# A change to a kernel

A Trainium2 kernel in raw Bass. Each change is traced through the code before it is run; then its result is given, and at the end why.

## The inputs

From the reference program:

~~~python
kernel_name = 'mk_seq_postln_d1_jaxref_r8_9094c1'
~~~

The reference program's inputs, by name, type and shape:

~~~text
L0_attn_x: float32 [2, 512, 512]
L0_attn_in_proj_w: float32 [18560, 512]
L0_attn_conv_w: float32 [10240, 1, 4]
L0_attn_conv_b: float32 [10240]
L0_attn_dt_bias: float32 [128]
L0_attn_A_log: float32 [128]
L0_attn_D: float32 [128]
L0_attn_norm_w: float32 [8192]
L0_attn_out_proj_w: float32 [512, 8192]
L0_ffn_lora_A: float32 [8, 16, 512]
L0_ffn_lora_B: float32 [8, 512, 16]
L0_ffn_W: float32 [512, 512]
L0_ffn_bias: float32 [512]
L0_ffn_lora_weights: float32 [8]
~~~

## The kernel

This version passes the check below. Parts that the changes do not touch are left out, as marked.

~~~python
import concourse.bass as bass
from concourse import mybir
from contextlib import ExitStack
F32 = mybir.dt.float32
F32R = mybir.dt.float32r
ALU = mybir.AluOpType
ACT = mybir.ActivationFunctionType
AX = mybir.AxisListType
P = 128
BATCH, SEQ, HID = 2, 512, 512
TOK = BATCH * SEQ
KC = HID // P
HEADS, HD, NST, GROUPS, TAPS = 128, 64, 128, 8, 4
INTER = HEADS * HD
CHUNKS = TOK // P
CPB = CHUNKS // BATCH
UNITS = 2 * GROUPS
UH = HEADS // UNITS
UT = UH * HD // P
GW = INTER // GROUPS
EPS = 1e-5
TILE_GATE, TILE_HS, TILE_B, TILE_C, TILE_DT = 0, INTER // P, 2 * INTER // P, 2 * INTER // P + GROUPS, 2 * INTER // P + 2 * GROUPS
WORK = [
# ... lines 24 to 29 left out
FIRST = [("DT", 0, (0, 1)), ("B", 0, (0, 1)), ("G0", 0, (0,)), ("C", 0, (0, 1)), ("G0", 1, (0,)), ("H", 0, (0, 1)),
         ("G0", 2, (0,)), ("H", 1, (0, 1)), ("G0", 3, (0,)), ("H", 2, (0, 1)), ("H", 3, (0, 1))]
class Tile:
    def __init__(self, kind, j, batches, n, item, e):
        self.kind, self.j, self.batches, self.n, self.item, self.e = kind, j, batches, n, item, e
def _tiles(work, e):
    out, n, item = [], 0, 0
    for step_e, chunk, (kind, j, batches) in work:
        out.append((step_e, chunk, Tile(kind, j, batches, n, item, step_e)))
        n, item = n + 1, item + len(batches)
    return out, n, item
_pro, PRE_TILES, PRE_ITEMS = _tiles([(1, 7, w) for w in FIRST], 1)
PROLOGUE = [t for _, _, t in _pro]
_all, GRP_TILES, GRP_ITEMS = _tiles([(e, c, w) for e in range(2) for c in range(8) for w in WORK[e][c]], 0)
STEP_TILES = [[[t for te, tc, t in _all if (te, tc) == (e, c)] for c in range(8)] for e in range(2)]
LOOP_TILES = [t for _, _, t in _all]
BANKS = 3
assert PRE_ITEMS % BANKS == 0 and GRP_ITEMS % BANKS == 0 and GRP_TILES % 2 == 0
WO_LOADS = {STEP_TILES[0][4][0].n: (0, 1, (0, 1, 2, 3)), STEP_TILES[1][4][0].n: (1, 0, (0, 1)), 2: (0, 0, (2, 3))}
def wait(eng, sem, value):
    if not (isinstance(value, int) and value <= 0):
        eng.wait_ge(sem, value)
def bcast(ap, at, n):
    dims = [list(d) for d in ap.ap]
    return bass.AP(tensor=ap.tensor, offset=ap.offset, ap=dims[:at] + [[0, n]] + dims[at:])
def mixer_ffn_kernel(nc, x_t, x_tok, w_t, unit_chan, group_chan, dt_bias, a_log, wo_t,
                     ffn_w, lora_a, lora_b, lora_w, ffn_bias, eye, upper, out):
    ctx = ExitStack()
    with ctx:
        def sb(name, shape, dt=F32):
            return ctx.enter_context(nc.sbuf_tensor(name, shape, dt))
        def sem(name):
            return ctx.enter_context(nc.semaphore(name))
        def pair(name):
            return [sem(f"{name}{i}") for i in range(2)]
        acum_d = nc.dram_tensor("acum_d", (HEADS, TOK), F32, kind="Internal").ap()
        eacum_d = nc.dram_tensor("eacum_d", (HEADS, TOK), F32, kind="Internal").ap()
        elast_d = nc.dram_tensor("elast_d", (HEADS, CHUNKS), F32, kind="Internal").ap()
        tok_d = nc.dram_tensor("tok_d", (P, UNITS, 3 * CHUNKS * UH), F32, kind="Internal").ap()
# ... lines 69 to 73 left out
        cT = sb("cT", [P, TOK])
        b_tok = sb("b_tok", [P, CHUNKS, NST])
        cb = sb("cb", [P, CHUNKS, P])
        raw = sb("raw", [P, 2, 512])
        wo_raw = sb("wo_raw", [P, 2, HID])
# ... lines 79 to 88 left out
        state = sb("state", [P, UH, HD])
        acc = sb("acc", [P, CHUNKS, HID])
        half = sb("half", [P, CHUNKS, HID])
        sqs = sb("sqs", [P, CHUNKS, P])
        sqt = sb("sqt", [P, P])
        tok = sb("tok", [P, 2, 3, CHUNKS, UH])
        elast = sb("elast", [P, 2, UH, CHUNKS])
        uch = sb("uch", [P, 2, UT * (TAPS + 1) + 2 * UT])
        gch = sb("gch", [P, 2, TAPS + 1])
        ident, tri = sb("ident", [P, P]), sb("tri", [P, P])
        ones = sb("ones", [P, 1])
        var, rs = sb("var", [P, CHUNKS]), sb("rs", [P, CHUNKS])
        minus_half = sb("minus_half", [P, 1])
        small = sb("small", [P, 4])
# ... lines 103 to 106 left out
        lw = sb("lw", [P, 1])
        conv_w = lambda uslot, j, k: uch[:, uslot, (TAPS + 1) * j + k:(TAPS + 1) * j + k + 1]
        d_skip = lambda uslot: uch[:, uslot, UT * (TAPS + 1):UT * (TAPS + 1) + UT]
        norm_w = lambda uslot, j: uch[:, uslot, UT * (TAPS + 2) + j:UT * (TAPS + 2) + j + 1]
        proj = [ctx.enter_context(nc.psum_tensor(f"proj{i}", [P, SEQ], F32)) for i in range(BANKS)]
        p_hid = ctx.enter_context(nc.psum_tensor("p_hid", [P, UH, HD], F32))
        p_yd = ctx.enter_context(nc.psum_tensor("p_yd", [P, UT, P], F32))
        p_st = ctx.enter_context(nc.psum_tensor("p_st", [P, 512], F32))
        p_out = ctx.enter_context(nc.psum_tensor("p_out", [P, HID], F32))
        p_misc = ctx.enter_context(nc.psum_tensor("p_misc", [P, 512], F32))
# ... lines 117 to 124 left out
        proj_free = [sem(f"proj_free{i}") for i in range(BANKS)]
        tap3_done, tap2_done, tap1_done = sem("tap3_done"), sem("tap2_done"), sem("tap1_done")
        hs_ready, b_ready, c_ready = sem("hs_ready"), sem("b_ready"), sem("c_ready")
        hid_ready, xdt_ready, xd_ready = sem("hid_ready"), sem("xdt_ready"), sem("xd_ready")
        cb_ready, cb_taken = sem("cb_ready"), sem("cb_taken")
        seg_ready, clamped, exp_ready, mix_ready = sem("seg_ready"), sem("clamped"), sem("exp_ready"), sem("mix_ready")
        yoff_ready, yoff_scaled = sem("yoff_ready"), sem("yoff_scaled")
        yd_ready, dskip_done, dh_ready, y_ready = sem("yd_ready"), sem("dskip_done"), sem("dh_ready"), sem("y_ready")
        gated, ghi_ready, glo_ready, sq_ready, sqs_ready = sem("gated"), sem("ghi_ready"), sem("glo_ready"), sem("sq_ready"), sem("sqs_ready")
        sqt_ready = sem("sqt_ready")
        st_ready, state_decayed, state_ready = sem("st_ready"), sem("state_decayed"), sem("state_ready")
        out_ready, half_saved, out_summed, out_added = sem("out_ready"), sem("half_saved"), sem("out_summed"), sem("out_added")
        var_ready, var_taken, rs_ready = sem("var_ready"), sem("var_taken"), sem("rs_ready")
        dve_pre, act_pre, pe_pre, pool_pre = sem("dve_pre"), sem("act_pre"), sem("pe_pre"), sem("pool_pre")
        acum_stored, toks_stored = sem("acum_stored"), sem("toks_stored")
        scanned, tok_laid, tok_here = sem("scanned"), sem("tok_laid"), sem("tok_here")
        bn_done, ln_stats, ln_rstd, ln_done = pair("bn_done"), pair("ln_stats"), pair("ln_rstd"), pair("ln_done")
        ln_shifted = sem("ln_shifted")
        ffn_loaded, coef_ready, stored = sem("ffn_loaded"), sem("coef_ready"), sem("stored")
        ln_turned, yt_copied, lora_mid, lora_copied, ffn_out, ffn_sum, biased = (
            sem("ln_turned"), sem("yt_copied"), sem("lora_mid"), sem("lora_copied"), sem("ffn_out"), sem("ffn_sum"),
            sem("biased"))
        sc = [hs[:, 1, k, :] for k in range(UT)] + [half[:, 2 * k:2 * k + 2, :].rearrange("p a b -> p (a b)") for k in range(4)]
        x_raw = hs[:, 0, :, :]
        tok_all = acc[:].rearrange("p a b -> p (a b)")[:, 0:3 * CHUNKS * HEADS].rearrange(
            "p (u q c h) -> p u q c h", u=UNITS, q=3, c=CHUNKS)
        ffn_ops = hs[:, 0, :, :].rearrange("p a b -> p (a b)")
        ffn_w_sb = ffn_ops[:, 0:KC * HID].rearrange("p (k n) -> p k n", k=KC)
        lora_a_sb = ffn_ops[:, KC * HID:KC * HID + KC * P].rearrange("p (k n) -> p k n", k=KC)
        lora_b_sb = ffn_ops[:, (KC + 1) * HID:(KC + 2) * HID]
        bias_sb = ffn_ops[:, (KC + 2) * HID:(KC + 3) * HID]
        yT = lambda t: raw[:, t % 2, :].rearrange("p (k l) -> p k l", k=KC)
        midT = lambda t: wo_raw[:, t % 2, 0:P]
        G = GROUPS - 1
        FFN_BANK = lambda t: proj[1][:] if t < CPB or t % 2 == 0 else p_st[:]
        block = ctx.enter_context(nc.Block())
        def step(g, e, c):
            return g * 16 + (8 * e + c)
        def carried(g, e, c):
            return g * 12 + (6 * e + 3 * (c // CPB) + c % CPB)
        def updates(g, e, c):
            return g * 12 + (6 * e + 3 * (c // CPB) + min(c % CPB + 1, 3))
        def decays(g, e, c):
            return g * 8 + (4 * e + 2 * (c // CPB) + min(c % CPB, 2))
        def after(e, c):
            return (0, e, c + 1) if c < 7 else ((0, 1, 0) if e == 0 else (1, 0, 0))
        def tile_n(g, t):
            return t.n if g is None else g * GRP_TILES + (PRE_TILES + t.n)
        def item_n(g, t, i):
            return t.item + i if g is None else g * GRP_ITEMS + (PRE_ITEMS + t.item + i)
        def bank(t, i):
            return (t.item + i) % BANKS
        def bank_use(g, t, i):
            k = (t.item + i) // BANKS + 1
            return k if g is None else g * (GRP_ITEMS // BANKS) + (PRE_ITEMS // BANKS + k)
        def conv_n(g, t, i):
            if g is None:
                return sum(2 for s in PROLOGUE if s.kind in "BCH" and s.n < t.n) + i + 1
            before = sum(2 for s in LOOP_TILES if s.kind in "BCH" and s.n < t.n)
            return g * (2 * (2 * UT + 2)) + (2 * (UT + 2) + before + i + 1)
        def unit_of(g, t):
            if g is None:
                return 0
            return 2 * g + (t.e if t.kind == "G1" else t.e + 1)
        def uslot_of(t):
            return t.e if t.kind == "G1" else 1 - t.e
        def wslot(g, t):
            return (t.n if g is None else PRE_TILES + t.n) % 2
        def tiles_of(e, c, last):
            return [t for t in STEP_TILES[e][c] if not (last and e == 1 and t.kind != "G1")]
        def split_after(e, c, i, last):
            n = STEP_TILES[e][c][i].n + 2
            off, t = divmod(n, GRP_TILES)
            t = LOOP_TILES[t]
            if last and (off or (t.e == 1 and t.kind != "G1")):
                return None
            return off, t
        def groups(eng, body):
            body(0, False)
            with eng.Fori(1, GROUPS - 1) as g:
                body(g, False)
            body(GROUPS - 1, True)
        def raw_round(g, t):
            return t.n // 2 + 1 if g is None else g * (GRP_TILES // 2) + ((PRE_TILES + t.n) // 2 + 1)
        def wo_src(j):
            return wo_raw[:, j, :] if j < 2 else c_new[:, (j - 2) * HID:(j - 1) * HID]
        def chan_count(g, t):
            if g is None:
                return 16
            return 48 * g + (32 if t.e == 0 else 80)
        def free_w(eng, g, t):
            seq = PROLOGUE if g is None else LOOP_TILES
            k = t.n - 2
            if k >= 0:
                eng.wait_ge(proj_ready, item_n(g, seq[k], len(seq[k].batches) - 1) + 1)
            elif g is not None:
                if isinstance(g, int) and g == 0:
                    p = PROLOGUE[k]
                    eng.wait_ge(proj_ready, item_n(None, p, len(p.batches) - 1) + 1)
                else:
                    p = LOOP_TILES[k]
                    eng.wait_ge(proj_ready, item_n(g - 1, p, len(p.batches) - 1) + 1)
        def load_unit(q, u, slot):
            q.dma_start(tok[:, slot].rearrange("p a b c -> p (a b c)"),
                         tok_d[:, bass.ds(u, 1), :].rearrange("p o n -> p (o n)")).then_inc(unit_loaded[slot], 16)
            load_elast(q, u, slot)
        def load_elast(q, u, slot):
            src = elast_d[bass.ds(u * UH, UH), :].rearrange("a b -> (a b)")
            q.dma_start(elast[:, slot].rearrange("p a b -> p (a b)"),
                         bass.AP(tensor=src.tensor, offset=src.offset, ap=[[0, P], [1, UH * CHUNKS]])).then_inc(unit_loaded[slot], 16)
        def load_channels(q, u, slot):
            q.dma_start(uch[:, slot, :], unit_chan[bass.ds(u, 1)].rearrange("o p n -> p (o n)")).then_inc(unit_loaded[slot], 16)
        def load_group(q, g):
            q.dma_start(gch[:].rearrange("p a b -> p (a b)"),
                         group_chan[bass.ds(g, 1)].rearrange("o p n -> p (o n)")).then_inc(group_loaded, 16)
        def load_decay(q, g, e, c):
            wait(q, yd_ready, step(g, e, c) - 1)
            src = acum_d[bass.ds((2 * g + e) * UH, UH), c * P:(c + 1) * P]
            q.dma_start(decay[:, c % 2], bass.AP(tensor=src.tensor, offset=src.offset,
                                                  ap=[[0, P], [TOK, UH], [1, P]])).then_inc(decay_loaded[c % 2], 16)
        def load_eac(q, g, e, c):
            slot = (carried(0, e, c) - 1) % 2
            wait(q, dh_ready, step(g, e, c) - 1)
            for h2 in range(2):
                src = eacum_d[bass.ds((2 * g + e) * UH + h2, 1), c * P:(c + 1) * P]
                q.dma_start(eac[h2 * HD:(h2 + 1) * HD, slot],
                             bass.AP(tensor=src.tensor, offset=src.offset,
                                     ap=[[0, HD], [2 * TOK, UT], [1, P]])).then_inc(eac_loaded[slot], 16)
        @block.sync
        def _(sp):
            def load_w(g, t):
                n = tile_n(g, t) - 1
                if g is None and t.n < 2:
                    n = 0
                wait(sp, w_hi_ready, n)
                wait(sp, w_lo_ready, n)
                sp.dma_start(raw[:, wslot(g, t), :], w_src(g, t)).then_inc(raw_loaded[wslot(g, t)], 16)
            def load_wo(g, e, j):
                n = (2 * g + (e - 1)) * UT + (j + 1)
                wait(sp, wo_hi_ready, n)
                wait(sp, wo_lo_ready, n)
                sp.dma_start(wo_src(j), wo_t[bass.ds((2 * g + e) * UT + j, 1)].rearrange("o p n -> p (o n)")
                             ).then_inc(wo_loaded[j], 16)
            def w_src(g, t):
                if t.kind == "DT":
                    at = TILE_DT
                elif t.kind in "BC":
                    at = {"B": TILE_B, "C": TILE_C}[t.kind] + (0 if g is None else g + 1)
                else:
                    at = (TILE_HS if t.kind == "H" else TILE_GATE) + unit_of(g, t) * UT + t.j
                return w_t[bass.ds(at, 1)].rearrange("o p n -> p (o n)")
# ... lines 276 to 295 left out
            with nc.allow_non_contiguous_dma(reason="one column per chunk, once"):
                sp.dma_start(elast_d.rearrange("h (c o) -> h c o", o=1),
                             sc[3].rearrange("p (c l) -> p c l", c=CHUNKS)[:, :, P - 1:P]).then_inc(acum_stored, 16)
            load_w(0, LOOP_TILES[0])
            sp.wait_ge(tok_laid, 6)
# ... lines 301 to 311 left out
            def body(g, last):
                for e in range(2):
                    for c in range(8):
                        for t in STEP_TILES[e][c]:
                            first = isinstance(g, int) and g == 0 and t.n < 2
                            if t in tiles_of(e, c, last) and not first:
                                load_w(g, t)
                            if t.n in WO_LOADS:
                                off, we, js = WO_LOADS[t.n]
                                if not (last and off):
                                    for j in js:
                                        load_wo(g + off, we, j)
            groups(sp, body)
            sp.wait_ge(gated, step(GROUPS - 1, 1, 0))
            for dst, src in ((ffn_w_sb, ffn_w), (lora_a_sb, lora_a), (lora_b_sb, lora_b),
                             (bias_sb, bass.AP(tensor=ffn_bias.tensor, offset=0, ap=[[0, P], [1, HID]])),
                             (lw[:], lora_w)):
                sp.dma_start(dst, src).then_inc(ffn_loaded, 16)
            for t in range(CHUNKS):
                sp.wait_ge(ln_done[1], t + 1)
                sp.dma_start(out[t], acc[:, t, :]).then_inc(stored, 16)
            sp.wait_ge(stored, 16 * CHUNKS)
        @block.tensor
        def _(pe):
            def project(g, t):
                n = tile_n(g, t)
                ws = wslot(g, t)
                pe.wait_ge(w_hi_ready, n + 1)
                pe.wait_ge(w_lo_ready, n + 1)
                for i, b in enumerate(t.batches):
                    dst = proj[bank(t, i)]
                    wait(pe, proj_free[bank(t, i)], bank_use(g, t, i) - 1)
                    cols = slice(b * SEQ, (b + 1) * SEQ)
                    for k in range(KC):
                        if t.kind == "DT" and i == 0:
                            pe.wait_ge(x_lo_ready, k + 1)
                        nc.tensor.matmul(dst[:], w_hi[:, ws, k, :], x_hi[:, k, cols], start=(k == 0), stop=False)
                        nc.tensor.matmul(dst[:], w_hi[:, ws, k, :], x_lo[:, k, cols], start=False, stop=False)
                        mm = nc.tensor.matmul(dst[:], w_lo[:, ws, k, :], x_hi[:, k, cols], start=False, stop=(k == KC - 1))
                    mm.then_inc(proj_ready, 1)
            def front(g, e, c):
                u = 2 * g + e
                wait(pe, xdt_ready, step(g, e, c))
                if c == 0 or c == CPB:
                    pe.wait_ge(hs_ready, 8 * u + 8)
                for j in range(UT):
                    mm = nc.tensor.transpose(p_hid[:, 2 * j:2 * j + 2, :].rearrange("p a b -> p (a b)"),
                                             hs[:, e, j, c * P:(c + 1) * P], ident[:])
                mm.then_inc(hid_ready, 1)
                if e == 0:
                    if c % CPB == 0:
                        pe.wait_ge(b_ready, 2 * g + 2)
                        pe.wait_ge(c_ready, 2 * g + 2)
                    wait(pe, cb_taken, 8 * g + c)
                    wait(pe, var_taken, 8 * g - 2 + min(c, 2))
                    cols = slice(c * P, (c + 1) * P)
                    nc.tensor.matmul(p_misc[:, 0:P], bT[:, cols], cT[:, cols], start=True, stop=True)
                    nc.tensor.transpose(p_misc[:, P:2 * P], bT[:, cols], ident[:]).then_inc(cb_ready, 1)
            def project_out(g, e, c, last=False):
                s = step(g, e, c)
                if c == 0:
                    pe.wait_ge(wo_hi_ready, (2 * g + e + 1) * UT)
                    pe.wait_ge(wo_lo_ready, (2 * g + e + 1) * UT)
                pe.wait_ge(ghi_ready, s + 1)
                pe.wait_ge(glo_ready, s + 1)
                if e == 0:
                    if c == 0:
                        wait(pe, out_summed, 8 * g)
                    else:
                        pe.wait_ge(half_saved, 8 * g + c)
                else:
                    if c == 0:
                        pe.wait_ge(half_saved, 8 * g + 8)
                    else:
                        pe.wait_ge(out_summed, 8 * g + c)
                sl = c % 2
                for j in range(UT):
                    nc.tensor.matmul(p_out[:], g_hi[:, sl, j, :], wo_hi[:, j, :], start=(j == 0), stop=False)
                    nc.tensor.matmul(p_out[:], g_hi[:, sl, j, :], wo_lo[:, j, :], start=False, stop=False)
                    mm = nc.tensor.matmul(p_out[:], g_lo[:, sl, j, :], wo_hi[:, j, :], start=False, stop=(j == UT - 1))
                mm.then_inc(out_ready, 1)
                if e == 1:
                    pe.wait_ge(sqs_ready, s + 1)
                    pe.wait_ge(cb_taken, 8 * g + (8 if c < 6 or last else c + 3))
                    wait(pe, var_taken, 8 * g + c)
                    nc.tensor.matmul(p_misc[:, 2 * P:2 * P + 1], sqs[:, c, :], ones[:], start=True, stop=True).then_inc(var_ready, 1)
            def to_tokens(n, src):
                banks = [p_hid[:].rearrange("p a b -> p (a b)"), p_yd[:].rearrange("p a b -> p (a b)")]
                for h in range(2):
                    wait(pe, tok_laid, n + h - 1)
                    for i in range(4):
                        mm = nc.tensor.transpose(banks[h][:, i * P:(i + 1) * P], src[:, (4 * h + i) * P:(4 * h + i + 1) * P], ident[:])
                    mm.then_inc(pe_pre, 1)
            def turn(t):
                pe.wait_ge(ln_done[0], t + 1)
                wait(pe, yt_copied, t)
                if t == 0:
                    for tile in LOOP_TILES:
                        if tile.kind == "G1" and tile.e == 1:
                            pe.wait_ge(proj_free[bank(tile, 0)], bank_use(G, tile, 0))
                for k in range(KC):
                    mm = nc.tensor.transpose(proj[0][:, k * P:(k + 1) * P], acc[:, t, k * P:(k + 1) * P], ident[:])
                mm.then_inc(ln_turned, 1)
            def lora_down(t):
                pe.wait_ge(ffn_loaded, 80)
                pe.wait_ge(yt_copied, t + 1)
                wait(pe, lora_copied, t)
                for k in range(KC):
                    mm = nc.tensor.matmul(proj[2][:, 0:P], lora_a_sb[:, k, :], yT(t)[:, k, :],
                                          start=(k == 0), stop=(k == KC - 1))
                mm.then_inc(lora_mid, 1)
            def ffn(t):
                if t == CPB + 1:
                    pe.wait_ge(yoff_scaled, carried(G, 1, 7))
                wait(pe, ffn_sum, t if t <= CPB else t - 1)
                for k in range(KC):
                    nc.tensor.matmul(FFN_BANK(t), yT(t)[:, k, :], ffn_w_sb[:, k, :], start=(k == 0), stop=False)
                pe.wait_ge(lora_copied, t + 1)
                pe.wait_ge(coef_ready, 1)
                nc.tensor.matmul(FFN_BANK(t), midT(t), lora_b_sb, start=False, stop=True).then_inc(ffn_out, 1)
            for t in PROLOGUE[:6]:
                project(None, t)
            pe.wait_ge(cst_loaded, 64)
            pe.wait_ge(dve_pre, 5)
            to_tokens(0, sc[0])
            for t in PROLOGUE[6:8]:
                project(None, t)
            pe.wait_ge(scanned, 1)
            to_tokens(2, sc[2])
            pe.wait_ge(act_pre, 5)
            to_tokens(4, sc[4])
            for t in PROLOGUE[8:]:
                project(None, t)
            pe.wait_ge(tok_laid, 6)
            pe.wait_ge(pool_pre, 1)
            def body(g, last):
                for e in range(2):
                    for c in range(8):
                        s = step(g, e, c)
                        todo = list(tiles_of(e, c, last))
                        if c % CPB:
                            pe.wait_ge(state_ready, updates(g, e, c - 1))
                            for j in range(UT):
                                mm = nc.tensor.matmul(p_st[:, j * P:(j + 1) * P],
                                                      state[:, 2 * j:2 * j + 2, :].rearrange("p a b -> p (a b)"),
                                                      cT[:, c * P:(c + 1) * P], start=True, stop=True)
                            mm.then_inc(yoff_ready, 1)
                        ffn_step = last and e == 1
                        if todo:
                            project(g, todo.pop(0))
                        if isinstance(g, int) and s == 0:
                            front(0, 0, 0)
                        pe.wait_ge(xdt_ready, s + 1)
                        pe.wait_ge(mix_ready, s + 1)
                        wait(pe, y_ready, s)
                        for h in range(UH):
                            mm = nc.tensor.matmul(p_yd[(h % 2) * HD:(h % 2 + 1) * HD, h // 2, :],
                                                  xdt[:, c % 2, h, :], decay[:, c % 2, h, :], start=True, stop=True)
                        mm.then_inc(yd_ready, 1)
                        if c % CPB != CPB - 1:
                            pe.wait_ge(xd_ready, updates(g, e, c))
                            wait(pe, yoff_scaled, carried(g, e, c))
                            nc.tensor.matmul(p_st[:], b_tok[:, c, :], xd[:].rearrange("p a b -> p (a b)"),
                                             start=True, stop=True).then_inc(st_ready, 1)
                        off, ne, ncn = after(e, c)
                        if not (last and off):
                            front(g + off, ne, ncn)
                        if ffn_step and c >= 4:
                            ffn(c - 4)
                        if ffn_step and c >= 3:
                            turn(c - 3)
                        if c == 1:
                            for t in todo:
                                project(g, t)
                            todo = []
                        if c:
                            project_out(g, e, c - 1, last)
                        elif e:
                            project_out(g, 0, 7)
                        elif not (isinstance(g, int) and g == 0):
                            project_out(g - 1, 1, 7)
                        for t in todo:
                            project(g, t)
                        if ffn_step and c >= 3:
                            lora_down(c - 3)
            groups(pe, body)
            project_out(G, 1, 7, True)
            turn(5)
            ffn(4)
            lora_down(5)
            turn(6)
            ffn(5)
            lora_down(6)
            turn(7)
            ffn(6)
            lora_down(7)
            ffn(7)
        @block.scalar
        def _(act):
            def split_hi(g, t):
                s = wslot(g, t)
                act.wait_ge(raw_loaded[s], 16 * raw_round(g, t))
                free_w(act, g, t)
                nc.scalar.activation(w_hi[:, s].rearrange("p a b -> p (a b)"), raw[:, s, :], ACT.Copy).then_inc(w_hi_ready, 1)
            def drain_proj(g, t):
                for i, b in enumerate(t.batches):
                    act.wait_ge(proj_ready, item_n(g, t, i) + 1)
                    src = proj[bank(t, i)][:]
                    u, us = unit_of(g, t), uslot_of(t)
                    cols = slice(b * SEQ, (b + 1) * SEQ)
                    if t.kind in ("G0", "G1"):
                        wait(act, gated, 8 * u if t.kind == "G1" else 8 * u - 4)
                        nc.scalar.activation(gate[:, b, t.j, :], src, ACT.Silu).then_inc(proj_free[bank(t, i)], 1)
                        continue
                    if t.kind == "H":
                        wait(act, gated, 8 * u - 8)
                        dst, w, bias = hs[:, us, t.j, cols], conv_w(us, t.j, 3), conv_w(us, t.j, 4)
                        act.wait_ge(unit_loaded[us], chan_count(g, t))
                    else:
                        k = "BC".index(t.kind)
                        if t.kind == "C":
                            wait(act, c_ready, 0 if g is None else 2 * g + 2)
                            wait(act, wo_lo_ready, 0 if g is None else (2 * g + 2) * UT)
                        dst, w, bias = (bT, c_new)[k][:, cols], gch[:, k, 3:4], gch[:, k, 4:5]
                        act.wait_ge(group_loaded, 16 if g is None else 16 * g + 32)
                    nc.scalar.activation(dst, src, ACT.Identity, scale=w, bias=bias).then_inc(tap3_done, 1)
            def silus(g, tiles):
                for t in tiles:
                    for i, b in enumerate(t.batches):
                        cols = slice(b * SEQ, (b + 1) * SEQ)
                        act.wait_ge(proj_free[bank(t, i)], bank_use(g, t, i))
                        if t.kind == "H":
                            v = hs[:, uslot_of(t), t.j, cols]
                            nc.scalar.activation(v, v, ACT.Silu).then_inc(hs_ready, 1)
                        elif t.kind == "B":
                            nc.scalar.activation(bT[:, cols], bT[:, cols], ACT.Silu).then_inc(b_ready, 1)
                        else:
                            nc.scalar.activation(cT[:, cols], c_new[:, cols], ACT.Silu).then_inc(c_ready, 1)
            def lookahead(g, e, c, i, last):
                nxt = split_after(e, c, i, last)
                if nxt:
                    split_hi(g + nxt[0], nxt[1])
            def wo_split_hi(g, e, js):
                for j in js:
                    act.wait_ge(wo_loaded[j], 32 * g + 16 * (e + 1))
                    wait(act, out_ready, step(g, e, 0))
                    nc.scalar.activation(wo_hi[:, j, :], wo_src(j), ACT.Identity,
                                         scale=norm_w(e, j)).then_inc(wo_hi_ready, 1)
            shifted = [0]
            def normalize(w, t):
                act.wait_ge(ln_rstd[w], t + 1)
                nc.scalar.activation(acc[:, t, :], acc[:, t, :], ACT.Identity, bias=minus_mean[:, w]).then_inc(ln_shifted, 1)
                shifted[0] += 1
                act.wait_ge(ln_shifted, shifted[0])
                nc.scalar.activation(acc[:, t, :], acc[:, t, :], ACT.Identity, scale=rstd[:, w]).then_inc(ln_done[w], 1)
            def copy_turned(t):
                act.wait_ge(ln_turned, t + 1)
                wait(act, ffn_out, t - 1)
                nc.scalar.activation(yT(t), proj[0][:].rearrange("p (k l) -> p k l", k=KC),
                                     ACT.Copy).then_inc(yt_copied, 1)
            def copy_lora(t):
                act.wait_ge(lora_mid, t + 1)
                nc.scalar.activation(midT(t), proj[2][:, 0:P], ACT.Copy).then_inc(lora_copied, 1)
            def exps(g, e, c):
                act.wait_ge(clamped, step(g, e, c) + 1)
                nc.scalar.activation(decay[:, c % 2], decay[:, c % 2], ACT.Exp).then_inc(exp_ready, 1)
            def pre_tile(k):
                t = PROLOGUE[k]
                drain_proj(None, t)
                if k + 2 < PRE_TILES:
                    split_hi(None, PROLOGUE[k + 2])
                else:
                    split_hi(0, LOOP_TILES[k + 2 - PRE_TILES])
            for k in range(KC):
                act.wait_ge(x_loaded[k], 16)
                nc.scalar.activation(x_hi[:, k, :], x_raw[:, k, :], ACT.Copy).then_inc(x_hi_ready, 1)
                if k == 0:
                    split_hi(None, PROLOGUE[0])
            split_hi(None, PROLOGUE[1])
            act.wait_ge(cst_loaded, 64)
            nc.scalar.activation(small[:, 2:3], small[:, 1:2], ACT.Exp).then_inc(act_pre, 1)
            split_hi(None, PROLOGUE[2])
            for b in range(BATCH):
                act.wait_ge(proj_ready, b + 1)
                nc.scalar.activation(sc[0][:, b * SEQ:(b + 1) * SEQ], proj[b][:], ACT.Identity,
                                     bias=small[:, 0:1]).then_inc(proj_free[b], 1)
            act.wait_ge(dve_pre, 1)
            nc.scalar.activation(sc[2], sc[1], ACT.Exp).then_inc(act_pre, 1)
            act.wait_ge(act_pre, 2)
            act.wait_ge(pool_pre, 1)
            nc.scalar.activation(sc[3], sc[2], ACT.Identity, bias=ones[:]).then_inc(act_pre, 1)
            pre_tile(1)
            act.wait_ge(act_pre, 3)
            nc.scalar.activation(sc[4], sc[3], ACT.Ln).then_inc(act_pre, 1)
            pre_tile(2)
            silus(None, [PROLOGUE[1]])
            pre_tile(3)
            pre_tile(4)
            pre_tile(5)
            silus(None, [PROLOGUE[3]])
            pre_tile(6)
            act.wait_ge(scanned, 1)
            act.wait_ge(act_pre, 4)
            v = sc[4].rearrange("p (c l) -> p c l", c=CHUNKS)
            a = sc[2].rearrange("p (c l) -> p c l", c=CHUNKS)
            for c in range(CHUNKS):
                ins = nc.scalar.activation(v[:, c, :], a[:, c, :], ACT.Exp, scale=-1.0, bias=a[:, c, P - 1:P])
            ins.then_inc(act_pre, 1)
            nc.scalar.activation(sc[3], sc[2], ACT.Exp).then_inc(act_pre, 1)
            pre_tile(7)
            silus(None, [PROLOGUE[5]])
            pre_tile(8)
            pre_tile(9)
            silus(None, [PROLOGUE[7]])
            pre_tile(10)
            silus(None, [PROLOGUE[9]])
            exps(0, 0, 0)
            silus(None, [PROLOGUE[10]])
            act.wait_ge(acum_stored, 48)
            act.wait_ge(toks_stored, 16)
            def body(g, last):
                for e in range(2):
                    for c in range(8):
                        s = step(g, e, c)
                        off, ne, ncn = after(e, c)
                        tiles = tiles_of(e, c, last)
                        if e == 1 and c == 7 and not last:
                            act.wait_ge(yoff_ready, carried(g, 1, 7))
                            silus(g, [t for t in LOOP_TILES if t.kind == "C"])
                        if tiles:
                            drain_proj(g, tiles[0])
                            lookahead(g, e, c, 0, last)
                        if not (last and off):
                            exps(g + off, ne, ncn)
                        act.wait_ge(gated, s + 1)
                        wait(act, out_ready, s - 1)
                        nc.scalar.activation(g_hi[:, c % 2].rearrange("p a b -> p (a b)"), y[:].rearrange("p a b -> p (a b)"),
                                             ACT.Copy).then_inc(ghi_ready, 1)
                        wait(act, sqs_ready, s)
                        nc.scalar.activation(ysq[:], y[:], ACT.Square).then_inc(sq_ready, 1)
                        o2, e2, c2 = after(ne, ncn)
                        if not (last and off + o2):
                            load_decay(act, g + (off + o2), e2, c2)
                            if c2 % CPB:
                                load_eac(act, g + (off + o2), e2, c2)
                        if c == 7 and not (last and e >= 0 and 2 * (GROUPS - 1) + e + 2 >= UNITS):
                            load_unit(act, 2 * g + (e + 2), e)
                            load_channels(act, 2 * g + (e + 2), e)
                        if e == 0 and c == 4 and not last:
                            act.wait_ge(tap1_done, conv_n(None, PROLOGUE[2], 1) if isinstance(g, int) and g == 0
                                        else conv_n(g - 1, [t for t in LOOP_TILES if t.kind == "C"][0], 1))
                            load_group(act, g + 1)
                        for i, t in enumerate(tiles[1:], 1):
                            lookahead(g, e, c, i, last)
                            drain_proj(g, t)
                        silus(g, [t for t in tiles if t.kind == "H"])
                        if (e, c) == (1, 2) and not last:
                            silus(g, [t for t in LOOP_TILES if t.kind == "B"])
                        if c == 0:
                            wo_split_hi(g, e, range(UT))
                        if last and e == 1:
                            if c >= 3:
                                copy_turned(c - 3)
                            if c >= 2:
                                normalize(0, c - 2)
                            if c >= 3:
                                copy_lora(c - 3)
                            if c >= 5:
                                normalize(1, c - 5)
                        if (e == 0 and c > 0) or (e == 1 and c == 0):
                            pc = c - 1 if e == 0 else 7
                            act.wait_ge(out_ready, step(g, 0, pc) + 1)
                            wait(act, out_added, 8 * g - 7 + pc)
                            nc.scalar.activation(half[:, pc, :], p_out[:], ACT.Copy).then_inc(half_saved, 1)
            groups(act, body)
            for t in range(5, CHUNKS):
                copy_turned(t)
                copy_lora(t)
        @block.gpsimd
        def _(pool):
            def split_lo(g, t):
                s = wslot(g, t)
                pool.wait_ge(w_hi_ready, tile_n(g, t) + 1)
                nc.gpsimd.tensor_tensor(w_lo[:, s].rearrange("p a b -> p (a b)"), raw[:, s, :],
                                        w_hi[:, s].rearrange("p a b -> p (a b)").bitcast(F32), ALU.subtract).then_inc(w_lo_ready, 1)
            def decay_hidden(g, e, c):
                if c % CPB == CPB - 1:
                    return
                pool.wait_ge(xdt_ready, step(g, e, c) + 1)
                wait(pool, st_ready, updates(g, e, c) - 1)
                nc.gpsimd.tensor_tensor(xd[:], xdt[:, c % 2], bcast(tok[:, e, 2, c, :], 2, HD), ALU.mult).then_inc(xd_ready, 1)
            def segsum(g, e, c):
                pool.wait_ge(decay_loaded[c % 2], 16 * (8 * g + (4 * e + c // 2 + 1)))
                if c == 0 and not (isinstance(g, int) and 2 * g + e == 0):
                    pool.wait_ge(unit_loaded[e], 48 * g + 32)
                nc.gpsimd.tensor_tensor(decay[:, c % 2], decay[:, c % 2], bcast(tok[:, e, 0, c, :], 2, P), ALU.add).then_inc(seg_ready, 1)
            def skip(g, e, c):
                if c == 0:
                    pool.wait_ge(hs_ready, 8 * (2 * g + e) + 8)
                nc.gpsimd.tensor_tensor(dh[:], hs[:, e, :, c * P:(c + 1) * P], bcast(d_skip(e), 2, P), ALU.mult
                                        ).then_inc(dskip_done if c % CPB else dh_ready, 1)
            nc.gpsimd.memset(ones[:], 1.0)
            nc.gpsimd.memset(minus_half[:], -0.5).then_inc(pool_pre, 1)
# ... lines 715 to 724 left out
            def body(g, last):
                for e in range(2):
                    for c in range(8):
                        s = step(g, e, c)
                        off, ne, ncn = after(e, c)
                        if not (last and off):
                            segsum(g + off, ne, ncn)
                        if c % CPB:
                            pool.wait_ge(dskip_done, carried(g, e, c))
                            pool.wait_ge(yoff_scaled, carried(g, e, c))
                            nc.gpsimd.tensor_tensor(dh[:], dh[:], eac[:, (carried(0, e, c) - 1) % 2], ALU.add).then_inc(dh_ready, 1)
                        if c % CPB in (1, 2):
                            pool.wait_ge(yoff_ready, carried(g, e, c))
                            pool.wait_ge(state_ready, updates(g, e, c) - 1)
                            nc.gpsimd.tensor_tensor(state[:], state[:], bcast(elast[:, e, :, c], 2, HD), ALU.mult).then_inc(state_decayed, 1)
# ... lines 740 to 762 left out
            def gate_y(g, e, c):
                pool.wait_ge(y_ready, step(g, e, c) + 1)
                if c == CPB:
                    for t in [t for t in LOOP_TILES if t.kind == "G1" and t.e == e]:
                        pool.wait_ge(proj_free[bank(t, 0)], bank_use(g, t, 0))
                elif c == 0:
# ... lines 769 to 772 left out
                    for t in tiles:
                        pool.wait_ge(proj_free[bank(t, 0)], bank_use(gg, t, 0))
                nc.gpsimd.tensor_tensor(y[:], y[:], gate[:, c // CPB, :, (c % CPB) * P:(c % CPB + 1) * P],
                                        ALU.mult).then_inc(gated, 1)
            def inv_rms(g, c):
                pool.wait_ge(var_taken, 8 * g + c + 1)
                nc.gpsimd.tensor_tensor(rs[:, c:c + 1], var[:, c:c + 1], minus_half[:], ALU.pow).then_inc(rs_ready, 1)
            def lagged_rms(g, e, c):
                if e == 1 and c > 1:
                    inv_rms(g, c - 2)
                elif e == 0 and c < 2 and not (isinstance(g, int) and g == 0):
                    inv_rms(g - 1, 6 + c)
            def rstd_of(w, t):
                pool.wait_ge(ln_stats[w], t + 1)
                nc.gpsimd.tensor_tensor(rstd[:, w], mv[:, w, 1:2], minus_half[:], ALU.pow).then_inc(ln_rstd[w], 1)
            def add_bias(t):
                if t == 0:
                    pool.wait_ge(ffn_loaded, 80)
                pool.wait_ge(ln_turned, t + 1)
                nc.gpsimd.tensor_tensor(acc[:, t, :], acc[:, t, :], bias_sb, ALU.add).then_inc(biased, 1)
# ... lines 793 to 807 left out
        def _(dve):
            def tap(g, t, i, shift):
                b = t.batches[i]
                src = proj[bank(t, i)]
                if t.kind == "H":
                    dst, w = hs[:, uslot_of(t), t.j, b * SEQ:(b + 1) * SEQ], conv_w(uslot_of(t), t.j, TAPS - 1 - shift)
# ... lines 814 to 821 left out
            def conv(g, t):
                for i in range(len(t.batches)):
                    for shift in (1, 2, 3):
                        tap(g, t, i, shift)
            def clamp(g, e, c):
                dve.wait_ge(seg_ready, step(g, e, c) + 1)
                nc.vector.tensor_scalar(decay[:, c % 2], decay[:, c % 2], 0.0, None, ALU.min).then_inc(clamped, 1)
            def front(g, e, c):
                dve.wait_ge(hid_ready, step(g, e, c) + 1)
                nc.vector.tensor_tensor(xdt[:, c % 2], p_hid[:], bcast(tok[:, e, 1, c, :], 2, HD), ALU.mult).then_inc(xdt_ready, 1)
                if e == 0:
                    dve.wait_ge(cb_ready, 8 * g + c + 1)
                    wait(dve, mix_ready, step(g, 0, c) - 8 + 1)
                    nc.vector.tensor_tensor(cb[:, c, :], p_misc[:, 0:P], tri[:], ALU.mult)
                    nc.vector.tensor_copy(b_tok[:, c, :], p_misc[:, P:2 * P]).then_inc(cb_taken, 1)
            def mix(g, e, c):
                dve.wait_ge(exp_ready, step(g, e, c) + 1)
                dve.wait_ge(cb_taken, 8 * g + (c + 1 if e == 0 else 8))
                nc.vector.tensor_tensor(decay[:, c % 2], decay[:, c % 2], bcast(cb[:, c, :], 1, UH), ALU.mult).then_inc(mix_ready, 1)
            def add_out(g, c):
                dve.wait_ge(out_ready, step(g, 1, c) + 1)
                dve.wait_ge(half_saved, 8 * g + c + 1)
                nc.vector.tensor_tensor(half[:, c, :], half[:, c, :], p_out[:], ALU.add).then_inc(out_summed, 1)
                dve.wait_ge(var_ready, 8 * g + c + 1)
                wait(dve, rs_ready, 8 * g + c)
                nc.vector.tensor_scalar(var[:, c:c + 1], p_misc[:, 2 * P:2 * P + 1], 1.0 / GW, EPS, ALU.mult, ALU.add).then_inc(var_taken, 1)
            def wo_split_lo(g, e, js):
                for j in js:
                    dve.wait_ge(wo_hi_ready, (2 * g + e) * UT + (j + 1))
                    nc.vector.scalar_tensor_tensor(out=wo_lo[:, j, :], in0=wo_src(j), scalar=norm_w(e, j),
                                                   in1=wo_hi[:, j, :].bitcast(F32), op0=ALU.mult, op1=ALU.subtract).then_inc(wo_lo_ready, 1)
            def add_normed(g, c):
                dve.wait_ge(rs_ready, 8 * g + c + 1)
                dve.wait_ge(out_summed, 8 * g + c + 1)
                wait(dve, out_added, 8 * g + c)
                nc.vector.scalar_tensor_tensor(out=acc[:, c, :], in0=half[:, c, :], scalar=rs[:, c:c + 1], in1=acc[:, c, :],
                                               op0=ALU.mult, op1=ALU.add).then_inc(out_added, 1)
            def ln_stats_1(w, t):
                if w == 0:
                    dve.wait_ge(out_added, 8 * G + t + 1)
                else:
                    dve.wait_ge(ffn_sum, t + 1)
                wait(dve, ln_done[w], t)
                wait(dve, bn_done[w], 2 * t)
                nc.vector.bn_stats(stats[:, w, :], acc[:, t, :]).then_inc(bn_done[w], 1)
            def ln_stats_2(w, t):
                dve.wait_ge(bn_done[w], 2 * t + 1)
                nc.vector.bn_aggr(mv[:, w, :], stats[:, w, :]).then_inc(bn_done[w], 1)
            def ln_stats_3(w, t):
                dve.wait_ge(bn_done[w], 2 * t + 2)
                nc.vector.tensor_scalar(minus_mean[:, w], mv[:, w, 0:1], -1.0, None, ALU.mult)
                nc.vector.tensor_scalar(mv[:, w, 1:2], mv[:, w, 1:2], EPS, None, ALU.add).then_inc(ln_stats[w], 1)
            def ln_begin(w, t):
                ln_stats_1(w, t)
                ln_stats_2(w, t)
                ln_stats_3(w, t)
            def ln_end(w, t):
                dve.wait_ge(ln_rstd[w], t + 1)
                nc.vector.tensor_scalar(acc[:, t, :], acc[:, t, :], mv[:, w, 0:1], rstd[:, w], ALU.subtract,
                                        ALU.mult).then_inc(ln_done[w], 1)
            def add_ffn(t):
                dve.wait_ge(biased, t + 1)
                dve.wait_ge(ffn_out, t + 1)
                nc.vector.tensor_tensor(acc[:, t, :], acc[:, t, :], FFN_BANK(t), ALU.add).then_inc(ffn_sum, 1)
            count = [0]
            def chain(ins):
                count[0] += 1
                ins.then_inc(dve_pre, 1)
                dve.wait_ge(dve_pre, count[0])
            pre_taps = iter([(t, i, shift) for t in PROLOGUE if t.kind in "BCH" for i in range(BATCH) for shift in (1, 2, 3)])
            def taps(n):
                for _ in range(n):
                    tap(None, *next(pre_taps))
# ... lines 895 to 912 left out
            for k in range(7):
                taps(1 if k < 6 else 0)
                d = 1 << k
                src = sc[1 + k % 2].rearrange("p (c l) -> p c l", c=CHUNKS)
                dst = sc[2 - k % 2].rearrange("p (c l) -> p c l", c=CHUNKS)
                chain(nc.vector.tensor_copy(dst[:, :, :d], src[:, :, :d]))
                ins = nc.vector.tensor_tensor(dst[:, :, d:], src[:, :, d:], src[:, :, :P - d], ALU.add)
# ... lines 920 to 942 left out
            def body(g, last):
                for e in range(2):
                    for c in range(8):
                        s = step(g, e, c)
                        off, ne, ncn = after(e, c)
                        if c % CPB:
                            dve.wait_ge(yoff_ready, carried(g, e, c))
                            slot = (carried(0, e, c) - 1) % 2
                            dve.wait_ge(eac_loaded[slot], 32 * (6 * g + ((carried(0, e, c) - 1) // 2 + 1)))
                            nc.vector.tensor_tensor(eac[:, slot], p_st[:].rearrange("p (a b) -> p a b", a=UT), eac[:, slot],
                                                    ALU.mult).then_inc(yoff_scaled, 1)
                        tiles = [t for t in tiles_of(e, c, last) if t.kind in "BCH"]
                        more = not (last and off)
# ... lines 956 to 973 left out
                        nc.vector.tensor_tensor(y[:], p_yd[:], dh[:], ALU.add).then_inc(y_ready, 1)
                        if c % CPB != CPB - 1:
                            dve.wait_ge(st_ready, updates(g, e, c))
                            pst = p_st[:].rearrange("p (a b) -> p a b", a=UH)
                            if c % CPB:
                                dve.wait_ge(state_decayed, decays(g, e, c))
                                nc.vector.tensor_tensor(state[:], state[:], pst, ALU.add).then_inc(state_ready, 1)
# ... lines 981 to 1000 left out
                        elif e == 0 and c < 2 and not (isinstance(g, int) and g == 0):
                            add_normed(g - 1, 6 + c)
                        ffn_step = last and e == 1
                        lns = [(w, c - (2, 5)[w]) for w in range(2) if ffn_step and c >= (2, 5)[w]]
                        if ffn_step and c == 3:
                            dve.wait_ge(ffn_loaded, 80)
                            nc.vector.tensor_scalar(lora_b_sb, lora_b_sb, lw[:], 2.0, ALU.mult, ALU.mult).then_inc(coef_ready, 1)
# ... lines 1008 to 1030 left out
                        elif e == 0 and c == 0 and not (isinstance(g, int) and g == 0):
                            add_out(g - 1, 7)
                        if ffn_step and c >= 4:
                            add_ffn(c - 4)
            groups(dve, body)
# ... lines 1036 to 1046 left out
            ln_end(1, 4)
            for t in range(5, CHUNKS):
                add_ffn(t)
                ln_begin(1, t)
                ln_end(1, t)
def kernel(L0_attn_x, L0_attn_in_proj_w, L0_attn_conv_w, L0_attn_conv_b, L0_attn_dt_bias, L0_attn_A_log, L0_attn_D,
# ... lines 1053 to 1056 left out
    def lay(a):
        return np.ascontiguousarray(np.asarray(a))
# ... lines 1059 to 1066 left out
    arrays = {
        "x_t": lay(x.T.reshape(KC, P, TOK).transpose(1, 0, 2)),
        "x_tok": lay(x.reshape(CHUNKS, P, HID).transpose(1, 0, 2)),
        "w_t": lay(w.reshape(n_tiles, P, KC, P).transpose(0, 3, 2, 1).reshape(n_tiles, P, KC * P)),
        "unit_chan": lay(np.concatenate([conv_hs, d_ch, nw], axis=2)),
# ... lines 1072 to 1084 left out
    ins = [nc.dram_tensor(k, a.shape, mybir.dt.from_np(a.dtype), kind="ExternalInput").ap() for k, a in arrays.items()]
    out = nc.dram_tensor("out", (CHUNKS, P, HID), F32, kind="ExternalOutput").ap()
# ... lines 1087 to 1090 left out
~~~

## The check

Each version is built for the chip and then run in the instruction-level simulator with its race detector on. The run must end, and the outputs must be finite and agree with the reference within bounds. A version can fail by a data race, a semaphore race, a deadlock, NaN or inf, wrong values, a read of memory that it has not written, or a refusal by the build. The simulator fills memory that was never written with NaN and refuses most reads of bytes that still belong to an earlier tile.

## Change 1, to the kernel above

~~~diff
--- before.py
+++ after.py
@@ -156,7 +156,8 @@
         yT = lambda t: raw[:, t % 2, :].rearrange("p (k l) -> p k l", k=KC)
         midT = lambda t: wo_raw[:, t % 2, 0:P]
         G = GROUPS - 1
-        FFN_BANK = lambda t: proj[1][:] if t < CPB or t % 2 == 0 else p_st[:]
+        FFN_BANK = lambda t: proj[1 + t % 2][:]
+        LORA_BANK = p_misc[:, 3 * P:4 * P]
         block = ctx.enter_context(nc.Block())
         def step(g, e, c):
             return g * 16 + (8 * e + c)
@@ -417,13 +418,11 @@
                 pe.wait_ge(yt_copied, t + 1)
                 wait(pe, lora_copied, t)
                 for k in range(KC):
-                    mm = nc.tensor.matmul(proj[2][:, 0:P], lora_a_sb[:, k, :], yT(t)[:, k, :],
+                    mm = nc.tensor.matmul(LORA_BANK, lora_a_sb[:, k, :], yT(t)[:, k, :],
                                           start=(k == 0), stop=(k == KC - 1))
                 mm.then_inc(lora_mid, 1)
             def ffn(t):
-                if t == CPB + 1:
-                    pe.wait_ge(yoff_scaled, carried(G, 1, 7))
-                wait(pe, ffn_sum, t if t <= CPB else t - 1)
+                wait(pe, ffn_sum, t - 1)
                 for k in range(KC):
                     nc.tensor.matmul(FFN_BANK(t), yT(t)[:, k, :], ffn_w_sb[:, k, :], start=(k == 0), stop=False)
                 pe.wait_ge(lora_copied, t + 1)
@@ -476,8 +475,6 @@
                         off, ne, ncn = after(e, c)
                         if not (last and off):
                             front(g + off, ne, ncn)
-                        if ffn_step and c >= 4:
-                            ffn(c - 4)
                         if ffn_step and c >= 3:
                             turn(c - 3)
                         if c == 1:
@@ -494,18 +491,13 @@
                             project(g, t)
                         if ffn_step and c >= 3:
                             lora_down(c - 3)
+                            ffn(c - 3)
             groups(pe, body)
             project_out(G, 1, 7, True)
-            turn(5)
-            ffn(4)
-            lora_down(5)
-            turn(6)
-            ffn(5)
-            lora_down(6)
-            turn(7)
-            ffn(6)
-            lora_down(7)
-            ffn(7)
+            for t in range(5, CHUNKS):
+                turn(t)
+                lora_down(t)
+                ffn(t)
         @block.scalar
         def _(act):
             def split_hi(g, t):
@@ -571,7 +563,7 @@
                                      ACT.Copy).then_inc(yt_copied, 1)
             def copy_lora(t):
                 act.wait_ge(lora_mid, t + 1)
-                nc.scalar.activation(midT(t), proj[2][:, 0:P], ACT.Copy).then_inc(lora_copied, 1)
+                nc.scalar.activation(midT(t), LORA_BANK, ACT.Copy).then_inc(lora_copied, 1)
             def exps(g, e, c):
                 act.wait_ge(clamped, step(g, e, c) + 1)
                 nc.scalar.activation(decay[:, c % 2], decay[:, c % 2], ACT.Exp).then_inc(exp_ready, 1)
@@ -641,6 +633,8 @@
                         if tiles:
                             drain_proj(g, tiles[0])
                             lookahead(g, e, c, 0, last)
+                        if c == 1:
+                            wo_split_hi(g, e, (2, 3))
                         if not (last and off):
                             exps(g + off, ne, ncn)
                         act.wait_ge(gated, s + 1)
@@ -668,7 +662,7 @@
                         if (e, c) == (1, 2) and not last:
                             silus(g, [t for t in LOOP_TILES if t.kind == "B"])
                         if c == 0:
-                            wo_split_hi(g, e, range(UT))
+                            wo_split_hi(g, e, (0, 1))
                         if last and e == 1:
                             if c >= 3:
                                 copy_turned(c - 3)
~~~

### Trace

1. The diff, in order.
 - `FFN_BANK` becomes `proj[1 + t % 2]`, so `p_st` is no longer used by the FFN. `LORA_BANK` is new: `p_misc[:, 384:512]`.
 - `lora_down` writes `LORA_BANK` instead of `proj[2][:, 0:P]`.
 - `ffn` loses the `yoff_scaled` wait, and its `ffn_sum` wait becomes `t - 1`.
 - PE body: `ffn(c - 4)` is removed, and `ffn(c - 3)` is added behind `lora_down(c - 3)`.
 - PE tail: a plain loop of turn, lora_down, ffn for t = 5, 6, 7.
 - `copy_lora` on ACT reads `LORA_BANK`.
 - ACT body: `wo_split_hi` does j = 0, 1 at c = 0 and j = 2, 3 at c = 1, behind the first drain and lookahead.

2. FFN banks. Does ffn(t) overwrite a sum that DVE has not added yet? ffn(0) uses proj[1], ffn(1) proj[2], ffn(2) proj[1] with `ffn_sum >= 1`, which is add_ffn(0). ffn(7) uses proj[2] and waits for 6, which covers add_ffn(5). Reuse distance is two, so `t - 1` is exact. With `p_st` gone from FFN use, the removed `yoff_scaled` wait guarded nothing that remains. Against the last gate tiles, `turn(0)` waits on `proj_free` for each G1 tile with e == 1, and it precedes ffn(0) on PE. This place closes.

3. SBUF of the FFN tail. yT(t) is `raw[:, t % 2]`: `copy_turned(t)` waits `ffn_out` at t - 1, so ffn(t - 2) has finished reading the slot. midT(t) is `wo_raw[:, t % 2, 0:P]`: ACT runs `copy_lora(t)` behind that same `copy_turned(t)`, so ffn(t - 2) is again complete. wo_raw's earlier readers are wo splits of (G, 1); `project_out(G, 1, 0)` waits for `wo_lo_ready` at 16 * UT, in PE step c = 1, before lora_down(0) at c = 3. No fault follows here.

4. Does PE block for ever on `lora_copied` inside step c? At c = 3: turn(0), project_out(2), lora_down(0), then ffn(0) waits `lora_copied >= 1`. ACT in step 3 does copy_turned(0), normalize(0, 1), copy_lora(0). normalize(0, 1) needs `ln_rstd`, hence statistics of acc[1], hence project_out(1) of PE step 2 and `var_taken` for c = 1. None needs ffn(0). DVE's add_ffn(0) comes at c = 4 and its `ffn_out >= 1` is given at PE c = 3. `coef_ready` comes from DVE at c = 3, which needs `ffn_loaded >= 80`; SP issues those after gated step(G, 1, 0). The tail t = 5..7 follows ACT's copy_turned, copy_lora order. No cycle shows in the printed lines.

5. The wo split. Counts: j = 0, 1 and then 2, 3 raise `wo_hi_ready` in the same order, and `wo_split_lo` waits at j + 1 of each unit. Overwriting wo_hi 2, 3 is still guarded by `out_ready >= step(g, e, 0)`. For j = 2, 3 the source is c_new; C drains wait `wo_lo_ready` at (2g + 2) * UT, so c_new is not refilled early. PE needs all four at project_out(g, e, 0), in its step c = 1, after the first tile of that step is projected, and ACT's drain needs just that projection. Could DVE stall at c = 0 on j = 2, 3 before giving something PE needs for that projection? The call of `wo_split_lo` is among the left-out lines, so its place cannot be judged. No printed line shows a cycle.

6. `LORA_BANK`. p_misc is [P, 512] fp32: 2048 bytes per partition, one whole bank. Its columns: 0..127 cb, 128..255 the b transpose, 256 the variance, and now 384..511 the lora product. The bytes are disjoint, so a lost value by overwrite does not arise. `start=True` on lora clears accumulate bits in the bank; the variance is one matmul with start and stop, and the four lora matmuls are consecutive on PE, so no open sum is cut.

7. Who else touches that bank in the last group, e = 1? `front` writes cb only for e == 0. `project_out(G, 1, c)` writes column 256 and increments `var_ready`; DVE's `add_out` waits `var_ready >= 8 * g + c + 1` and reads `p_misc[:, 2 * P:2 * P + 1]`, then increments `var_taken`. The passing lines keep the bank exclusive across columns: cb matmuls wait `var_taken`, and the variance matmul waits `cb_taken`.

8. Is DVE's variance read ordered with lora_down? Take PE step c = 3, G = 7, s = 123. `project_out(7, 1, 2)` issues the variance matmul, raising `var_ready` to 59. Next on PE is lora_down(0): `ffn_loaded >= 80`, `yt_copied >= 1`, and a `lora_copied` wait that is skipped at t = 0. Then four matmuls write p_misc. DVE's read, released by `var_ready` 59, raises `var_taken` to 59; lora_down waits for nothing of it.

9. Does `yt_copied >= 1` imply it by another path? copy_turned(0) waits `ln_turned >= 1`, raised by turn(0), which PE issues before project_out(2). ACT's earlier waits in step 3 are `gated >= 124`, `out_ready >= 122` and `sqs_ready >= 123`. `gated` at 124 follows DVE's y of step 3, printed ahead of its add_out region; the read in question waits for `out_ready >= step(7, 1, 2) + 1` = 123, raised by the very project_out before lora_down. ACT asks only for 122. Hence no path orders the read before lora.

10. Middle and last. At c = 5, lora_down(2) follows the variance of c = 4 the same way; its `lora_copied >= 2` concerns ACT's earlier copy. In the tail, project_out(G, 1, 7) issues the last variance, then turn(5), lora_down(5); `yt_copied >= 6` again rests on ACT and ffn. copy_lora on ACT also reads the bank with no wait on `var_taken`, so it can meet DVE's read too. The following variance matmul is safe from copy_lora, as ffn(t) waits `lora_copied >= t + 1` first.

11. Does disjointness of columns save it? The Trainium skill's PSUM page says two engines on one bank and 32-partition quadrant at once raise a collision, disjoint columns included, and that reads against reads count. Both accesses span all 128 partitions. In the earlier code lora went to proj[2], a bank of its own at that time.

12. Ranking. The lora write in p_misc against DVE's unordered variance read is the one established fault, present from c = 3 of the last unit; the DVE wo split order remains unseen and secondary. The forecast is a PSUM bank conflict reported as a data race.

Verdict before the run: it fails with a data race (chance of passing: 12 in 100).

### Result

The version failed with a data race.

~~~text
PsumBankConflict: PSUM bank conflict (core 0): DVE READ(p_misc) and the earlier PE WRITE(p_misc) both use PSUM bank 7, partitions 0-31, and nothing orders them: the earlier instruction is PE instruction #7132 and engine DVE is only synchronized with PE instructions through #7128.
Prior Instruction I-4286 :  PE Matmult out=[dt.float32@p_misc_set+384:[[512, 128], [1, 128]]] in=[dt.float32@raw_set+384:[[1024, 128], [1, 128]], dt.float32@hs_set+2432:[[8192, 128], [1, 128]]] start_tensor_calc=False stop_tensor_calc=True tile_size=(128, 128) tile_position=(0, 0)  update:S[lora_mid]++1
Current Instruction I-9620 : DVE TensorScalarPtr wait:S[rs_ready]>=58 out=[dt.float32@var_set+2:[[8, 128], [1, 1]]] in=[dt.float32@p_misc_set+256:[[512, 128], [1, 1]], 0.0009765625, 0.00001] op0=AluOpType.mult reverse0=False op1=AluOpType.add reverse1=False apply_transpose=False is_tensor_scalar_addr=False is_scalar_tensor_tensor=False is_tensor_tensor_scan=False negate_second_output=False  update:S[var_taken]++1
~~~

## Trying a fix

Step 8 found it: PE #7132 is the last matmul of `lora_down(0)`, updating `lora_mid`; the DVE read waits `rs_ready>=58`, so c = 2, and knows PE only through #7128. `lora_down` must await `var_taken` for the newest variance, tail included, before writing bank 7; this also orders `copy_lora`.

~~~diff
--- before.py
+++ after.py
@@ -418,4 +418,5 @@
                 pe.wait_ge(yt_copied, t + 1)
                 wait(pe, lora_copied, t)
+                wait(pe, var_taken, 8 * G + min(t + 3, CHUNKS))
                 for k in range(KC):
                     mm = nc.tensor.matmul(LORA_BANK, lora_a_sb[:, k, :], yT(t)[:, k, :],
~~~

In step c, t is c - 3, so the wait asks for 8 * G + c, the variance of chunk c - 1; the tail asks for 64. The next variance matmul already follows `lora_copied`. The body wait is the count that `project_out` asks one step later, so only its earlier place is new. A deadlock would need DVE, or an engine that it waits for, to want later PE work before that `add_out`, whose call is left out. A second fault in the unseen tail is the other risk. Chance of passing: 86 in 100.

The patched version passed the check.

The run confirms that the `var_taken` wait in `lora_down` cures the conflict, in the simulator and not on a chip, with the whole change kept. It orders the read of the newest variance; in the tail the same 64 is asked again for t = 6 and 7, which adds nothing. Given up is the overlap of `lora_down`, and the `ffn` behind it, with that read. The try rested on left-out lines for the place of the `add_out` calls that its new waits depend on, in DVE's body and in its tail. The FFN bank hunks were not tested alone.

## Why change 1 failed

The rule that decides the case, in the message and the Trainium skill's PSUM page, is that two engines may not touch one bank and quadrant unordered, even at disjoint columns. Before the change `proj[2]` kept the lora product out of the variance's bank. By that page a chip raises `PSUM_COLLISION` when the two overlap in time, and colliding readers mostly get wrong data (not run).

The trace in hindsight. The forecast was right, by the real cause: steps 8 and 9 found the pair and showed that `yt_copied` does not order it.

Step 5 is false in "ACT's drain needs just that projection": `drain_proj` also waits on `gated` for gate and H tiles, `unit_loaded` for H, `group_loaded` for B and C, and `c_ready` and `wo_lo_ready` for C.

Step 5 left the place of `wo_split_lo` open because its call is left out. The patched version keeps the split wo hunks and passes, which settles that doubt in the simulator.

Step 9's list of ACT's earlier waits in step 3 is incomplete: `exps` also waits for `clamped` at 125, `load_decay` for `yd_ready` at 124 and `load_eac` for `dh_ready` at 124. Its conclusion stands, since the message says that nothing orders the pair.

Step 10's `copy_lora` against DVE's read is not in the message. The patched version orders that pair too, since `copy_lora` waits for `lora_mid`, which now comes after the read.

To carry over. When a PSUM result is moved into spare columns of a bank, check that the new writes and the new reads are each ordered against every other engine's reads and writes of the same bank and quadrant, since disjoint columns give no protection.
